# A change to a kernel

A Trainium2 kernel in raw Bass. Each change is traced through the code before it is run; then its result is given, and at the end why.

## The inputs

From the reference program:

~~~python
kernel_name = 'mk_early_fusion_d1_tok_img1024_r4_0dfabd'
~~~

The reference program's inputs, by name, type and shape:

~~~text
x: float32 [16, 3, 128, 128]
txt: float32 [16, 77, 256]
L0_tok_ln1_g: float32 [768]
L0_tok_ln1_b: float32 [768]
L0_tok_W: float32 [256, 768]
L0_tok_b: float32 [256]
L0_tok_ln2_g: float32 [256]
L0_tok_ln2_b: float32 [256]
L0_attn_wq: float32 [256, 256]
L0_attn_bq: float32 [256]
L0_attn_wk: float32 [256, 256]
L0_attn_bk: float32 [256]
L0_attn_wv: float32 [256, 256]
L0_attn_bv: float32 [256]
L0_attn_wp: float32 [256, 256]
L0_attn_bp: float32 [256]
L0_ffn_W1: float32 [8, 256, 512]
L0_ffn_b1: float32 [8, 512]
L0_ffn_W3: float32 [8, 256, 512]
L0_ffn_b3: float32 [8, 512]
L0_ffn_W2: float32 [8, 512, 256]
L0_ffn_b2: float32 [8, 256]
L0_ffn_Wg: float32 [256, 8]
L0_ffn_bg: float32 [8]
L0_ffn_Wf: float32 [256, 256]
L0_ffn_bf: float32 [256]
~~~

## The kernel

This version passes the check below. Parts that the changes do not touch are left out, as marked.

~~~python
import concourse.bass as bass
from concourse import mybir
from contextlib import ExitStack
from collections import namedtuple
import math
Step = namedtuple("Step", "j half quarter z x")
def early_fusion_block(nc, A, out):
    fp32 = mybir.dt.float32
    bf16 = mybir.dt.bfloat16
    fp16 = mybir.dt.float16
    ALU = mybir.AluOpType
    ACT = mybir.ActivationFunctionType
    AX = mybir.AxisListType
    P = 128
    B = 16
    C, PS = 3, 16
    G = 8
    IMG = G * G
    TXT = 77
    T = IMG + TXT
    TL = T - P
    N = B * T
    D = 256
    KD = D // P
    H, HD = 16, 16
    E, HID = 8, 512
    MH = HID // P
    NI = G
    NT = NI + (TXT + 7) // 8
    LAST = TXT - 8 * (NT - NI - 1)
    NP = NT * P
    EPS = 1e-5
    BIG = -1e30
    SCALE = HD ** -0.5
    FC = C * PS * PS // P
    QG = [(0, 0, 8), (0, 8, 8), (1, 0, 6), (1, 6, 5), (1, 11, 5), (2, 0, 16)]
    PART = [(0, IMG), (IMG, T - LAST), (T - LAST, T)]
    SROWS = 3 * HD
    TS = 160
    NS = 3
    WM = KD * HID
    WE = 2 * KD * HID + MH * D
    NST = (2 * N + E * (P - 1)) // P
    GG = [(0, 6), (6, 6), (12, 6)]
    GR = [(0, 12), (12, 6)]
    QR = H // KD * TL
    ORDER = list(range(NI, NT)) + list(range(NI))
    def tile_rows(i):
        return P if i < NT - 1 else B * LAST
    def flat_cols(v, g):
        part, b0, n = g
        return v.rearrange("p (b t) -> p b t", t=T)[:, b0:b0 + n, PART[part][0]:PART[part][1]]
    def tile_cols(v, g):
        part, b0, n = g
        if part == 0:
            return v[:, 0:NI * P].rearrange("p (w b hh) -> p b hh w", w=NI, b=B)[:, b0:b0 + n]
        if part == 1:
            return v[:, NI * P:(NT - 1) * P].rearrange("p (j b t) -> p b j t", b=B, t=8)[:, b0:b0 + n]
        o = (NT - 1) * P
        return v[:, o + LAST * b0:o + LAST * (b0 + n)].rearrange("p (b t) -> p b t", t=LAST)
    def tile_order(v, b, part):
        if part == 0:
            return v[:, :, 0:NI * P].rearrange("p k (w c) -> p k w c", c=P)[:, :, :, 8 * b:8 * b + 8].rearrange(
                "p k w hh -> p k hh w")
        if part == 1:
            return v[:, :, NI * P:(NT - 1) * P].rearrange("p k (j c) -> p k j c", c=P)[:, :, :, 8 * b:8 * b + 8]
        o = (NT - 1) * P + LAST * b
        return v[:, :, o:o + LAST]
    def dram_tile(v, i):
        if i < NI:
            return v[:, i:IMG:G, :]
        a = IMG + 8 * (i - NI)
        return v[:, a:min(a + 8, T), :]
    qk_dram = nc.dram_tensor("qk_scratch", (2, 2, D, N), fp16, kind="Internal").ap()
    x2_dram = nc.dram_tensor("x2_scratch", (NP, 2 * D), fp16, kind="Internal").ap()
    y_dram = nc.dram_tensor("y_scratch", (2 * NP + NST * P, D), fp32, kind="Internal").ap()
    v_dram = nc.dram_tensor("v_scratch", (B, T, 2 * H * (HD + 1)), fp16, kind="Internal").ap()
    ctx = ExitStack()
    with ctx:
        def sb(name, shape, dt=fp32):
            return ctx.enter_context(nc.sbuf_tensor(name, shape, dt))
        def sem(name):
            return ctx.enter_context(nc.semaphore(name))
# ... lines 84 to 92 left out
        before = sb("before", [P, P], bf16)
        jmask = sb("jmask", [P, 4])
        qsel = sb("qsel", [P, TL], fp16)
        bmask = sb("bmask", [P, H // KD])
        qtmp = sb("qtmp", [P, H // KD, TL])
        qsel2 = sb("qsel2", [P, TL])
        sel = sb("sel", [P, E, P], fp16)
        brow = sb("brow", [P, 2 * HID + D], fp16)
# ... lines 101 to 114 left out
        img = shared_a.rearrange("p (c y x) -> p c y x", c=C, y=PS)
        qk = shared_b.bitcast(fp16).rearrange("p (w s n) -> p w s n", w=4, s=2)
        xnT = shared_c[:, :].bitcast(fp16).rearrange("p (s k n) -> p s k n", s=2, k=KD)
        WU = WM // 2
        stage = sb("stage", [P, 2, WU])
        spare = weights[:, 21312:24576]
        SQ, SK = NS * H * TS // 2, NS * H * (T + 3) // 2
# ... lines 122 to 129 left out
        NB = 6
# ... lines 131 to 134 left out
        def ln1(f, w):
            k = NB + 4 * (f % C) + 2 * w + f // C
            return cols[:, k:k + 1]
# ... lines 138 to 140 left out
        BP, BF = range(2)
# ... lines 142 to 151 left out
        xn = sb("xn", [P, 2, D])
        vt = spare[:, 10 * D:10 * D + 2 * H * (HD + 1)].bitcast(fp16).rearrange("p (b s h d) -> p b s h d", b=2, s=2, h=H)
        Qs = arena[:, 0:SQ].bitcast(fp16).rearrange("p (z h t) -> p z h t", z=NS, h=H)
        Ks = arena[:, SQ:SQ + SK].bitcast(fp16).rearrange("p (z h t) -> p z h t", z=NS, h=H)
        def stack(t, b, heads, cols, first=0, end=P):
            return t[first:end, b % NS, heads, cols]
        pw = arena[:, SQ + SK:SQ + SK + H * P].bitcast(fp16).rearrange("p (s h q) -> p s h q", s=2, h=H)
        HQ = H // 4
# ... lines 160 to 162 left out
        VW = 2 * H * (HD + 1)
        Vm_flat = sb("Vm", [P, NS * VW], fp16)
        Vm = Vm_flat[:, :].rearrange("p (z s h d) -> p z s h d", z=NS, s=2, h=H)
        Vl = sb("Vl", [TL, NS, 2, H, HD + 1], fp16)
        mx = sb("mx", [P, 2, H])
        mxl = sb("mxl", [P, 4])
        mall = sb("mall", [P, 2, 2, H], fp16)
        mT = sb("mT", [2 * H, 2, T], fp16)
        pl_words = sb("pl", [P, 2 * H * TL])
        plw = sb("plw", [P, 2, 2, H, TL], fp16)
        shift = sb("shift", [P, 1])
        rd = sb("rd", [P, H])
# ... lines 175 to 188 left out
        def part_of(n, dt=fp32):
            a = at_word[0]
            at_word[0] += n
            return shared_c[:, a:a + n] if dt == fp32 else shared_c[:, a:a + n].bitcast(dt)
        NX = 4
# ... lines 194 to 197 left out
        sh = part_of(HID, fp16).rearrange("p (z n) -> p z n", z=2)
        sl = part_of(HID, fp16).rearrange("p (z n) -> p z n", z=2)
        yt = part_of(2 * D).rearrange("p (z d) -> p z d", z=2)
        gy = [t[:, 0:NT * D].rearrange("p (t d) -> p t d", t=NT) for t in (shared_c, arena)]
        fT = arena[:, X0:X0 + 2 * D].rearrange("p (z k n) -> p z k n", z=2, k=KD)
        NM = 4
        mt = arena[:, X0 + 2 * D:X0 + (2 + NM) * D].rearrange("p (z d) -> p z d", z=NM)
        ot = arena[:, X0 + (2 + NM) * D:X0 + (4 + NM) * D].rearrange("p (z d) -> p z d", z=2)
        i32 = mybir.dt.int32
        E0, EW = X0 + 9 * D, NT * E
        def per_expert(k, dt=fp32):
            t = arena[:, E0 + k * EW:E0 + (k + 1) * EW]
            return (t if dt == fp32 else t.bitcast(dt)[:, 0:EW]).rearrange("p (t e) -> p t e", e=E)
        lg, rk = per_expert(0), per_expert(1)
        chosen = per_expert(2, bf16)
        slots = per_expert(4)
        gs = sb("gs", [P, NT])
        CW = GR[0][1] * E * E
        cmp1, cmp2 = (Vm_flat[:, CW * k:CW * (k + 1)].bitcast(bf16).rearrange("p (t a b) -> p t a b", b=E, a=E) for k in range(2))
        pick = arena[:, E0 + 5 * EW:E0 + 7 * EW].rearrange("p (k t e) -> p k t e", k=2, t=NT)
        slot_f = sb("slot_f", [P, 2, NT])
        slot_i = sb("slot_i", [P, 2, NT], i32)
        tile_f = sb("tile_f", [P, 2, NT])
        tile_h = sb("tile_h", [P, 2, NT], fp16)
        place = sb("place", [P, 2, NT], fp16)
        jh = sb("jh", [P, NST], fp16)
        gate = sb("gate", [P, 2, NT])
        more = per_expert(3, bf16).rearrange("p t e -> p (t e)").rearrange("p (e t) -> p e t", e=E)
        tiles_of = sb("tiles_of", [P, E])
        before_e = pick[:, 0, 0:E, :]
        zero_dram = nc.dram_tensor("zero_scratch", (2, H, T), fp16, kind="Internal").ap()
        tbase = sb("tbase", [P, E])
        tend = sb("tend", [P, E])
        jge = attended[:, 0:NST * E].rearrange("p (j e) -> p j e", e=E)
        jcol = pl_words[:, 0:8 * NST].rearrange("p (r j) -> p r j", j=NST)
        src_i = sb("src_i", [P, NST], i32)
        dst_i = sb("dst_i", [P, NST], i32)
        tab = sb("tab", [1, NST], i32)
        ps = ctx.enter_context(nc.psum_tensor("ps", [P, 8 * 512], fp32))
        def bank(k, n=512):
            return ps[:, 512 * k:512 * k + n]
        s_ws = sem("wtok_in"); s_img = sem("image_in"); s_par = sem("params_in"); s_col = sem("columns_in"); s_row = sem("rows_in"); s_wt2 = sem("weights_in")
        s_txt = sem("text_in"); s_wf = sem("wf_in"); s_zero = sem("zeros_out"); s_vout = [sem("v_out0"), sem("v_out1")]; s_qkout = sem("qk_out")
        s_stack = [sem(f"stack_in{z}") for z in range(NS)]; s_v = [sem(f"values_in{z}") for z in range(NS)]; s_mrow = [sem("mrow_in0"), sem("mrow_in1")]
        s_we = [sem("expert_w_in0"), sem("expert_w_in1")]; s_out = [sem("out_done0"), sem("out_done1")]
        s_x2 = sem("x2_out"); s_xg = [sem(f"xg_in{z}") for z in range(NX)]; s_y = [sem("y_out0"), sem("y_out1")]
        s_gy = [sem(f"outputs_in{g}") for g in range(3)]
        c_const = sem("consts_ready"); c_id = sem("ident_ready"); c_i0 = sem("consts_step"); c_hb = sem("h_plus_bp"); c_hf = sem("h_plus_bf")
        c_w = sem("w_split"); c_x2l = sem("x2_lo"); c_br = sem("brow_step")
        d_ = sem("vector_steps"); d_h0 = sem("h_tail_zeroed")
        d_ve = sem("var_ready"); d_wg = sem("wT_scaled"); d_crow = sem("crow_ready")
        d_tok = sem("patch_normed"); d_emb = sem("embed_taken"); d_xn = sem("xn_ready"); d_xT = sem("xnT_lo"); d_w16 = sem("wqkv_lo"); d_v = sem("v_ready")
        d_lo = sem("qk_lo"); d_pl = sem("exp_lo"); d_bp = sem("bp_ready"); d_g = sem("image_scaled"); d_mx = sem("max_taken"); d_ml = sem("last_max_taken"); d_mc = sem("max_rows_split")
        d_mT = sem("mT_ready"); d_at = sem("attn_normed"); d_pr = sem("residual_measured"); d_r = sem("residual_added"); d_x2 = sem("xn2_ready")
        d_lg = sem("logits_shifted"); d_ch = sem("choice_ready");         d_tab = sem("table_ready"); d_oh = sem("pairs_marked"); d_xi = sem("rows_known")
        d_u = sem("u_ready"); d_sl = sem("s_lo"); d_sT = sem("sT_copied"); d_y = sem("y_ready")
        d_mt = sem("mixed_ready"); d_o = sem("o_ready")
        a_wt = sem("wT_copied"); a_sd = sem("std_ready"); a_tT = sem("patchT_copied"); a_xT = sem("xnT_copied")
        a_hi = sem("qk_hi"); a_vh = sem("v_hi"); a_w16 = sem("wqkv_hi"); a_ph = sem("exp_hi"); a_ex = sem("exp_done"); a_aT = sem("attnT_copied"); a_wh = sem("w_hi")
        a_x2 = sem("x2f_copied"); a_x2h = sem("x2_hi"); a_ge = sem("gate_exp"); a_xh = sem("x_hi"); a_t3 = sem("h3_copied")
        a_s = sem("silu_done"); a_sh = sem("s_hi"); a_b = sem("biases_copied"); a_m = sem("first_weighed"); a_fT = sem("mixT_copied")
        p_wt = sem("wT_done"); p_cr = sem("crow_done"); p_tT = sem("patchT_done"); p_emb = sem("embed_done")
        p_xT = sem("xnT_done"); p_v = sem("v_done"); p_qk = sem("qk_done"); p_S = sem("S_done"); p_St = sem("St_done")
        p_mT = sem("mT_done"); p_pv = sem("pv_done"); p_aT = sem("attnT_done"); p_pj = sem("proj_done")
        p_x2 = sem("x2T_done"); p_lg = sem("logits_done"); p_inv = sem("slots_inverted"); p_cnt = sem("counts_done")
        p_X = sem("xT_done"); p_H3 = sem("h3_done"); p_H1 = sem("h1_done"); p_T = sem("sT_done"); p_O = sem("y_done")
        p_b = sem("biasT_done"); p_bv = sem("bvWp_done"); p_fT = sem("mixT_done"); p_f = sem("final_done")
        NPAR = 9
        def at_least(eng, s, n):
            if not (isinstance(n, int) and n <= 0):
                eng.wait_ge(s, n)
        def step(j):
            return Step(j, j // 2, j // 4, j % 2, j % 4)
        def shifted_step(t, n):
            return Step(t.j + n, t.half + (t.z + n) // 2, t.quarter + (t.x + n) // 4, (t.z + n) % 2, (t.x + n) % 4)
        def over_tiles(eng, body):
            for j in range(3):
                body(step(j))
            with eng.Fori(0, (NST - 7) // 4) as i:
                for c in range(4):
                    body(Step(i * 4 + (3 + c), i * 2 + (3 + c) // 2, i + (3 + c) // 4, (3 + c) % 2, (3 + c) % 4))
            for j in range(NST - 4, NST):
                body(step(j))
        def is_step(t, *js):
            return isinstance(t.j, int) and t.j in js
        block = ctx.enter_context(nc.Block())
        def qk_bank(u):
            part, _, n = QG[u % len(QG)]
            m = PART[part][1] - PART[part][0]
            return bank(u % 4, n * m).rearrange("p (b t) -> p b t", b=n)
        @block.sync
        def _(sp):
            sp.dma_start(wtok[:, :, :], A["L0_tok_W"].rearrange("(m p) f -> p m f", p=P)).then_inc(s_ws, 16)
            for c in range(C):
                sp.dma_start(shared_a[:, 2048 * c:2048 * (c + 1)],
                             A["x"][:, c, :, :].rearrange("b (hh y) x -> b hh (y x)", y=PS)).then_inc(s_img, 16)
            sp.wait_ge(d_h0, 1)
            for j in range(NT - NI):
                i = NI + j
                sp.dma_start(h[0:tile_rows(i), i, :], A["txt"][:, 8 * j:min(8 * j + 8, TXT), :]).then_inc(s_txt, 16)
            for w, name in enumerate(("wq", "wk", "wv", "wp")):
                sp.dma_start(wqkv[:, w, :, :] if w < 3 else wp[:, :, :], A["L0_attn_" + name].rearrange("(k p) n -> p k n", p=P)).then_inc(s_wt2, 16)
            sp.dma_start(wg[:, :, :], A["L0_ffn_Wg"].rearrange("(k p) n -> p k n", p=P)).then_inc(s_wt2, 16)
            for n, i in enumerate(ORDER):
                sp.wait_ge(d_v, n + 1)
                sp.dma_start(dram_tile(v_dram, i), vt[0:tile_rows(i), n % 2, :, :, :].rearrange("p s h d -> p (s h d)")
                             ).then_inc(s_vout[n % 2], 16)
            sp.wait_ge(c_br, 4)
            sp.dma_start(zero_dram[:, :, :], Qs[SROWS:SROWS + 2, 0, :, 0:T]).then_inc(s_zero, 16)
            for w in range(4):
                sp.wait_ge(d_lo, len(QG) * (w + 1))
                for k in range(2):
                    sp.dma_start(qk_dram[w // 2, k, P * (w % 2):P * (w % 2) + P, :], qk[:, w, k, :]).then_inc(s_qkout, 16)
            sp.wait_ge(s_vout[0], 16 * (NT // 2))
            sp.wait_ge(s_vout[1], 16 * (NT // 2))
            sp.wait_ge(s_qkout, 16 * 8)
            sp.wait_ge(s_zero, 16)
            def load_stack(b):
                z = b % NS
                if b >= NS:
                    sp.wait_ge(p_St, 3 * (b - NS) + 3)
                    sp.dma_start(stack(Qs, b, slice(0, H), slice(0, T), SROWS, SROWS + 2), zero_dram[:, :, :]).then_inc(s_stack[z], 16)
                t0 = b * T
                for w, dst, parts in ((0, Qs, (0, 1, 0)), (1, Ks, (0, 0, 1))):
                    for r, s in enumerate(parts):
                        sp.dma_start(stack(dst, b, slice(0, H), slice(0, T), HD * r, HD * (r + 1)),
                                     qk_dram[w, s, :, t0:t0 + T].rearrange("(h d) t -> d h t", d=HD)
                                     ).then_inc(s_stack[z], 16)
                if b >= NS:
                    sp.wait_ge(p_pv, b - NS + 1)
                sp.dma_start(Vm[:, z, :, :, :].rearrange("p s h d -> p (s h d)"), v_dram[b, 0:P, :]).then_inc(s_v[z], 16)
                sp.dma_start(Vl[:, z, :, :, :].rearrange("p s h d -> p (s h d)"), v_dram[b, P:T, :]).then_inc(s_v[z], 16)
            def load_mrow(b):
                sp.wait_ge(d_mT, b + 1)
                sp.wait_ge(p_S, 3 * b + 3)
                sp.dma_start(stack(Qs, b, slice(0, H), slice(0, T), SROWS, SROWS + 2), mT[:, b % 2, :]).then_inc(s_mrow[b % 2], 16)
            load_stack(0)
            load_stack(1)
            load_mrow(0)
            load_stack(2)
            for b in range(B):
                if b + 1 < B:
                    load_mrow(b + 1)
                if b + NS < B:
                    load_stack(b + NS)
            sp.wait_ge(d_pl, 5 * B)
            sp.dma_start(wf[:, :, :], A["L0_ffn_Wf"].rearrange("(k p) n -> p k n", p=P)).then_inc(s_wf, 16)
            for g, (t0, n) in enumerate(GG):
                sp.wait_ge(c_x2l, g + 1)
                sp.dma_start(x2_dram[P * t0:P * (t0 + n), :].rearrange("(t p) n -> p t n", p=P),
                             x2hl[:, t0:t0 + n, :, :].rearrange("p t s d -> p t (s d)")).then_inc(s_x2, 16)
            sp.wait_ge(d_y, NST)
            sp.wait_ge(s_y[0], 16 * ((NST + 1) // 2))
            sp.wait_ge(s_y[1], 16 * (NST // 2))
            for g, (t0, n) in enumerate(GG):
                full = n if t0 + n < NT else n - 1
                for k in range(2):
                    o = NP * k + P * t0
                    sp.dma_start(gy[k][:, t0:t0 + full, :], y_dram[o:o + P * full, :].rearrange("(t p) d -> p t d", p=P)
                                 ).then_inc(s_gy[g], 16)
                    if full < n:
                        o += P * full
                        sp.dma_start(gy[k][0:tile_rows(NT - 1), NT - 1, :], y_dram[o:o + tile_rows(NT - 1), :]).then_inc(s_gy[g], 16)
            for i in range(NT):
                sp.wait_ge(d_o, i + 1)
                sp.dma_start(dram_tile(out, i), ot[0:tile_rows(i), i % 2, :]).then_inc(s_out[i % 2], 16)
            sp.wait_ge(s_out[0], 16 * (NT // 2))
            sp.wait_ge(s_out[1], 16 * (NT // 2))
        @block.gpsimd
        def _(pool):
            nc.gpsimd.memset(ones[:, :], 1.0)
            nc.gpsimd.memset(ident[:, :], 0.0).then_inc(c_i0, 1)
            pool.wait_ge(c_i0, 1)
            nc.gpsimd.affine_select(out=ident[:, :], in_=ident[:, :], compare_op=ALU.not_equal, fill=1.0, base=0,
                                    pattern=[[-1, P]], channel_multiplier=1).then_inc(c_id, 1)
            for k, name in ((BP, "L0_attn_bp"), (BF, "L0_ffn_bf")):
                pool.dma_start(rows_h[:, k, :], A[name].rearrange("(o n) -> o n", o=1).to_broadcast([P, D])).then_inc(s_par, 16)
            pool.dma_start(bg_row[:, :], A["L0_ffn_bg"].rearrange("(o n) -> o n", o=1).to_broadcast([P, E])).then_inc(s_par, 16)
            for p0 in (0, 32):
                for name, o, n in (("b1", 0, HID), ("b3", HID, HID), ("b2", 2 * HID, D)):
                    pool.dma_start(braw[p0:p0 + E, o:o + n], A["L0_ffn_" + name]).then_inc(s_par, 16)
            for t, v in ((identb, 0.0), (identh, 0.0), (mask_q, 0.0), (mask_k, 0.0), (mask_l, 0.0),
# ... lines 380 to 393 left out
            def select(t, op, fill, base, pattern, cm):
                return nc.gpsimd.affine_select(out=t, in_=t, compare_op=op, fill=fill, base=base, pattern=pattern,
                                               channel_multiplier=cm)
# ... lines 397 to 403 left out
            select(sel[:, :, :], ALU.not_equal, 1.0, 0, [[-1, E], [0, P]], 1)
            select(bmask[:, :], ALU.is_ge, 0.0, 0, [[-TL, H // KD]], 1)
            select(qtmp[:, :, :], ALU.not_equal, 1.0, 0, [[-TL, H // KD], [-1, TL]], 1)
            select(jmask[:, :], ALU.is_ge, 0.0, 0, [[-32, 4]], 1)
            select(qsel[:, :], ALU.not_equal, 1.0, 0, [[-1, TL]], 1)
            nc.gpsimd.tensor_copy(iota_f[:, :], iota_i[:, :]).then_inc(c_i0, 1)
            pool.wait_ge(c_i0, 3)
            select(sel[:, :, :], ALU.not_equal, 1.0, -32, [[-1, E], [0, P]], 1)
            select(bmask[:, :], ALU.is_ge, 0.0, TL - 1, [[TL, H // KD]], -1)
            nc.gpsimd.tensor_copy(posv[:, :], iota_f[:, 0:P])
            nc.gpsimd.tensor_copy(jh[:, :], jv)
            nc.gpsimd.tensor_scalar(place[:, 0, :], jv[:, 0:NT], 1.0, 1.0, ALU.mult, ALU.add)
            nc.gpsimd.tensor_scalar(place[:, 1, :], jv[:, 0:NT], 1.0, 1.0 + NT, ALU.mult, ALU.add)
            select(jmask[:, :], ALU.is_ge, 0.0, 31, [[32, 4]], -1)
            select(qsel[:, :], ALU.not_equal, 1.0, -32, [[-1, TL]], 1).then_inc(c_i0, 1)
            pool.wait_ge(c_i0, 4)
            select(qsel[:, :], ALU.not_equal, 1.0, -64, [[-1, TL]], 1).then_inc(c_i0, 1)
            pool.wait_ge(c_i0, 5)
            select(qsel[:, :], ALU.not_equal, 1.0, -96, [[-1, TL]], 1).then_inc(c_const, 1)
            pool.wait_ge(s_par, 16 * NPAR)
            nc.gpsimd.tensor_copy(brow[0:E, :], braw[0:E, :]).then_inc(c_br, 1)
# ... lines 425 to 429 left out
            pool.wait_ge(p_emb, NI)
            nc.gpsimd.memset(Qs, 0.0)
            nc.gpsimd.memset(Ks, 1.0).then_inc(c_br, 1)
            pool.wait_ge(d_xn, NT)
            pool.wait_ge(d_bp, 1)
            nc.gpsimd.tensor_tensor(h[:, :, :], h[:, :, :], rows_h[:, BP:BP + 1, :].to_broadcast([P, NT, D]), ALU.add).then_inc(c_hb, 1)
            def load_w(u):
                m = u // 2
                w = A["L0_ffn_W" + "132"[m % 3]][m // 3].rearrange("(k p) n -> p k n", p=P)
                k = w.shape[1] // 2
                pool.dma_start(stage[:, u % 2, :].rearrange("p (k n) -> p k n", k=k), w[:, k * (u % 2):k * (u % 2 + 1), :]
                               ).then_inc(s_we[u % 2], 16)
# ... lines 442 to 451 left out
            def gather(j):
                pool.indirect_dma_start(out=xg[:, j % NX, :], out_offset=None, in_=x2_dram[:, :],
                                        in_offset=bass.IndirectOffsetOnAxis(ap=src_i[:, j:j + 1], axis=0)).then_inc(s_xg[j % NX], 16)
            for g, (t0, n) in enumerate(GG):
                pool.wait_ge(a_x2h, g + 1)
                nc.gpsimd.tensor_tensor(x2hl[:, t0:t0 + n, 1, :], xn2[:, t0:t0 + n, :], x2hl[:, t0:t0 + n, 0, :], ALU.subtract
# ... lines 458 to 472 left out
        def _(act):
            for w, name in enumerate(("L0_tok_ln1_g", "L0_tok_ln1_b")):
                act.dma_start(lnraw[2 * w:2 * w + 2, :], A[name].rearrange("(hf n) -> hf n", hf=2)).then_inc(s_col, 16)
            for w, name in enumerate(("L0_attn_bq", "L0_attn_bk", "L0_attn_bv")):
                act.dma_start(bqkv_raw[2 * w:2 * w + 2, :], A[name].rearrange("(m p) -> m p", p=P)).then_inc(s_col, 16)
            for k, name in ((BTOK, "L0_tok_b"), (G2, "L0_tok_ln2_g"), (B2, "L0_tok_ln2_b")):
# ... lines 479 to 483 left out
            nc.scalar.copy(cols[:, :], bank(3)[:, 256:256 + NB + 4 * C]).then_inc(a_b, 1)
            for k, (lo, hi) in enumerate(((0, 2), (2, NI))):
                act.wait_ge(d_ve, k + 1)
                nc.scalar.activation(sd[:, lo:hi], ve[:, lo:hi], ACT.Sqrt).then_inc(a_sd, 1)
# ... lines 488 to 499 left out
            def values_hi(n):
                act.wait_ge(p_v, n + 1)
                if n >= 2:
                    act.wait_ge(s_vout[n % 2], 16 * (n // 2))
                m = tile_rows(ORDER[n])
                nc.scalar.copy(vt[0:m, n % 2, 0, :, 0:HD], bank(6 + n % 2, D)[0:m, :].rearrange("p (h d) -> p h d", h=H)).then_inc(a_vh, 1)
            act.wait_ge(c_const, 1)
            for n, i in enumerate(ORDER):
                if n == 2:
                    act.wait_ge(d_ve, 4)
# ... lines 510 to 520 left out
            for u in range(4 * len(QG)):
                w, g = u // len(QG), QG[u % len(QG)]
                act.wait_ge(p_qk, u + 1)
                nc.scalar.activation(flat_cols(qk[:, w, 0, :], g), qk_bank(u), ACT.Identity,
                                     bias=bqk[:, w:w + 1]).then_inc(a_hi, 1)
            def keep_attended(b):
                act.wait_ge(p_aT, b + 1)
                o = bank(7, KD * T).rearrange("p (k t) -> p k t", k=KD)
                nc.scalar.copy(tile_order(aT, b, 0), o[:, :, 0:IMG].rearrange("p k (hh w) -> p k hh w", w=G))
                nc.scalar.copy(tile_order(aT, b, 1), o[:, :, IMG:T - LAST].rearrange("p k (j t) -> p k j t", t=8))
                nc.scalar.copy(tile_order(aT, b, 2), o[:, :, T - LAST:T]).then_inc(a_aT, 1)
            for b in range(B):
                for hf in range(2):
                    act.wait_ge(p_St, 3 * b + hf + 1)
                    for q in range(2):
                        if 4 * b + 2 * hf >= 2:
                            act.wait_ge(d_pl, 5 * b + 2 * hf + q - 1 if hf else 5 * b - 2 + q)
                        nc.scalar.activation(pm[q], bank(2 + q), ACT.Exp, bias=shift[:, 0:1], scale=SCALE).then_inc(a_ex, 1)
                    if b and not hf:
                        act.wait_ge(p_pv, b)
                    for q in range(2):
                        act.wait_ge(a_ex, 5 * b + 2 * hf + q + 1)
                        nc.scalar.copy(pw[:, 0, HQ * (2 * hf + q):HQ * (2 * hf + q + 1), :].rearrange("p h q -> p (h q)"), pm[q]
                                       ).then_inc(a_ph, 1)
                act.wait_ge(p_St, 3 * b + 3)
                if b:
                    act.wait_ge(d_pl, 5 * b)
                nc.scalar.activation(pl_words[:, 0:H * TL], bank(4, H * TL), ACT.Exp, bias=shift[:, 0:1], scale=SCALE)
                nc.scalar.activation(pl_words[0:TL, H * TL:2 * H * TL], ps[0:TL, 2048 + H * TL:2048 + 2 * H * TL],
                                     ACT.Exp, bias=shift[0:TL, 0:1], scale=SCALE).then_inc(a_ex, 1)
                act.wait_ge(a_ex, 5 * b + 5)
                nc.scalar.copy(plw[:, 0, :, :, :].rearrange("p k h q -> p (k h q)"), pl_words[:, :]).then_inc(a_ph, 1)
# ... lines 553 to 559 left out
            def norm_root(g):
                t0, n = GG[g]
                act.wait_ge(d_ve, 6 + g)
                nc.scalar.activation(sd[:, t0:t0 + n], ve[:, t0:t0 + n], ACT.Sqrt).then_inc(a_sd, 1)
# ... lines 564 to 583 left out
            def take_x(t):
                act.wait_ge(p_X, t.j + 1)
                at_least(act, p_H1, t.j - 1)
                nc.scalar.copy(xt[:, t.z, :, :, :].rearrange("p s k n -> p (s k n)"), bank(3, D).bitcast(fp16)).then_inc(a_xh, 1)
            def expert(t):
                act.wait_ge(p_H3, t.j + 1)
                at_least(act, d_u, t.j)
                nc.scalar.copy(t3, bank(0)).then_inc(a_t3, 1)
                if not is_step(t, NST - 1):
                    take_x(shifted_step(t, 1))
                act.wait_ge(d_u, t.j + 1)
                at_least(act, d_sl, t.j - 1)
                nc.scalar.activation(ss[:, t.z, :], uu, ACT.Silu).then_inc(a_s, 1)
                act.wait_ge(a_s, t.j + 1)
                at_least(act, p_T, t.j - 1)
                nc.scalar.copy(sh[:, t.z, :], ss[:, t.z, :]).then_inc(a_sh, 1)
            take_x(step(0))
            over_tiles(act, expert)
            def weigh_first(i):
                act.wait_ge(s_gy[i // 6], 64 if i // 6 == 2 else 32)
                if i >= NM:
                    act.wait_ge(p_fT, i - NM + 1)
                m = tile_rows(i)
                nc.scalar.activation(mt[0:m, i % NM, :], gy[0][0:m, i, :], ACT.Copy, scale=gate[0:m, 0, i:i + 1]).then_inc(a_m, 1)
# ... lines 608 to 618 left out
        def _(dve):
            V = nc.vector
            steps = [0]
            def link(ins):
                steps[0] += 1
                ins.then_inc(d_, 1)
                dve.wait_ge(d_, steps[0])
            V.memset(h[:, NT - 1, :], 0.0).then_inc(d_h0, 1)
            dve.wait_ge(s_img, 16 * C)
            def patch_stats(lo, hi, wait):
                for i in range(lo, hi):
                    for c in range(C):
                        last = V.bn_stats(st[:, i, c, :], img[:, c, :, PS * i:PS * (i + 1)])
                link(last)
                for i in range(lo, hi):
                    last = V.bn_aggr(mv[:, i, :], st[:, i, :, :].rearrange("p a b -> p (a b)"))
                link(last)
                V.tensor_scalar(ve[:, lo:hi], mv[:, lo:hi, 1], EPS, None, ALU.add).then_inc(d_ve, 1)
                dve.wait_ge(a_sd, wait)
                link(V.reciprocal(rstd[:, lo:hi], sd[:, lo:hi]))
            def patch_norm(i):
                if i >= 2:
                    dve.wait_ge(p_tT, i - 1)
                V.tensor_scalar(tokn[:, i % 2, :].rearrange("p (c y x) -> p c y x", c=C, y=PS),
                                img[:, :, :, PS * i:PS * (i + 1)],
                                mv[:, i, 0:1], rstd[:, i:i + 1], ALU.subtract, ALU.mult).then_inc(d_tok, 1)
            def take_embed(i):
                dve.wait_ge(p_emb, i + 1)
                link(V.tensor_tensor(h[:, i, :], bank(i % 2, D), crow[:, :], ALU.add))
                V.bn_stats(st[:, i, 0, :], h[:, i, :]).then_inc(d_emb, 1)
            def norm_begin(lo, hi):
                for i in range(lo, hi):
                    last = V.bn_aggr(mv[:, i, :], st[:, i, 0, :])
                link(last)
                V.tensor_scalar(ve[:, lo:hi], mv[:, lo:hi, 1], EPS, None, ALU.add).then_inc(d_ve, 1)
            def norm_end(lo, hi, wait):
                dve.wait_ge(a_sd, wait)
                link(V.reciprocal(rstd[:, lo:hi], sd[:, lo:hi]))
# ... lines 657 to 667 left out
            link(V.tensor_tensor(crow[:, :], bank(3, D), rows[:, BTOK, :], ALU.add))
            dve.wait_ge(s_txt, 16 * (NT - NI))
            for i in range(NI):
                if i + 2 < NI:
# ... lines 672 to 683 left out
            def take_v(n):
                dve.wait_ge(a_vh, n + 1)
                m = tile_rows(ORDER[n])
                V.tensor_tensor(vt[0:m, n % 2, 1, :, 0:HD], bank(6 + n % 2, D)[0:m, :].rearrange("p (h d) -> p h d", h=H),
                                vt[0:m, n % 2, 0, :, 0:HD], ALU.subtract).then_inc(d_v, 1)
            def block_norm(n):
                i = ORDER[n]
                if n >= 2:
                    dve.wait_ge(p_xT, n - 1)
                V.tensor_scalar(xn[:, n % 2, :], h[:, i, :], mv[:, i, 0:1], rstd[:, i:i + 1],
                                ALU.subtract, ALU.mult).then_inc(d_xn, 1)
            def image_norms(n):
# ... lines 696 to 698 left out
                if n == 1:
# ... lines 700 to 702 left out
                    link(last)
                half = slice(0, NI // 2) if n % 2 == 0 else slice(NI // 2, NI)
                if n in (2, 3):
                    V.tensor_tensor(h[:, half, :], h[:, half, :], rows[:, G2:G2 + 1, :].to_broadcast([P, NI // 2, D]), ALU.mult).then_inc(d_g, 1)
# ... lines 707 to 717 left out
            def take_xT(n):
                dve.wait_ge(a_xT, n + 1)
                i, m = ORDER[n], tile_rows(ORDER[n])
                V.tensor_tensor(xnT[:, 1, :, P * i:P * i + m], bank(4 + n % 2, D).rearrange("p (k t) -> p k t", k=KD)[:, :, 0:m],
                                xnT[:, 0, :, P * i:P * i + m], ALU.subtract).then_inc(d_xT, 1)
# ... lines 723 to 732 left out
            for u in range(4 * len(QG)):
                w, g = u // len(QG), QG[u % len(QG)]
                dve.wait_ge(a_hi, u + 1)
                V.scalar_tensor_tensor(out=flat_cols(qk[:, w, 1, :], g), in0=qk_bank(u), scalar=bqk[:, w:w + 1],
                                       in1=flat_cols(qk[:, w, 0, :], g), op0=ALU.add, op1=ALU.subtract).then_inc(d_lo, 1)
            dve.wait_ge(p_bv, 1)
            dve.wait_ge(s_par, 16 * NPAR)
# ... lines 740 to 766 left out
            def normalise(b):
                dve.wait_ge(p_pv, b + 1)
                main = bank(5, H * (HD + 1)).rearrange("p (h d) -> p h d", h=H)
                rest = bank(6, H * (HD + 1))[0:QR, :].rearrange("p (k h d) -> p k h d", k=KD, d=HD + 1)
                V.reciprocal(rd[:, :], main[:, :, HD])
                link(V.reciprocal(rdl[0:QR, :], rest[:, :, 0, HD]))
                if b:
                    dve.wait_ge(p_aT, b)
                V.tensor_tensor(at[:, :, :], main[:, :, 0:HD], rd[:, :].unsqueeze(2).to_broadcast([P, H, HD]), ALU.mult)
                for k in range(KD):
                    last = V.scalar_tensor_tensor(out=atl[0:QR, k, :].rearrange("p (h d) -> p h d", d=HD), in0=rest[:, k, :, 0:HD],
                                                  scalar=rdl[0:QR, k:k + 1],
                                                  in1=bmask[0:QR, :].unsqueeze(2).to_broadcast([QR, H // KD, HD]),
                                                  op0=ALU.mult, op1=ALU.mult)
                last.then_inc(d_at, 1)
            def exp_lo(b, u):
                dve.wait_ge(a_ph, 5 * b + u + 1)
                if u < 4:
                    hs = slice(HQ * u, HQ * (u + 1))
                    V.tensor_tensor(pw[:, 1, hs, :].rearrange("p h q -> p (h q)"), pm[u % 2],
                                    pw[:, 0, hs, :].rearrange("p h q -> p (h q)"), ALU.subtract).then_inc(d_pl, 1)
                else:
                    V.tensor_tensor(plw[:, 1, :, :, :].rearrange("p k h q -> p (k h q)"), pl_words[:, :],
                                    plw[:, 0, :, :, :].rearrange("p k h q -> p (k h q)"), ALU.subtract).then_inc(d_pl, 1)
# ... lines 791 to 809 left out
            def residual_stats(i):
                dve.wait_ge(d_r, i + 1)
                V.bn_stats(st[:, i, 0, :], h[:, i, :]).then_inc(d_pr, 1)
            for g, (t0, n) in enumerate(GG):
                for i in range(t0, t0 + n):
                    dve.wait_ge(p_pj, i + 1)
# ... lines 816 to 823 left out
                for i in range(t0, t0 + n):
                    V.tensor_scalar(xn2[:, i, :], h[:, i, :], mv[:, i, 0:1], rstd[:, i:i + 1],
                                    ALU.subtract, ALU.mult).then_inc(d_x2, 1)
            for g, (t0, n) in enumerate(GR):
                t1 = t0 + n
                ln = lg[:, t0:t1, :]
# ... lines 830 to 871 left out
            M = 2 * NT
# ... lines 873 to 882 left out
            for m in range(M):
                V.tensor_scalar(pos_of[:, m, :], posv[:, :], slot_f[:, m // NT, m % NT:m % NT + 1], None, ALU.is_equal).then_inc(d_oh, 1)
            one = slice(0, 1)
            link(V.tensor_tensor(jge[one, :, :], jv[one, :].unsqueeze(2).to_broadcast([1, NST, E]),
                                 tend[one, :].unsqueeze(1).to_broadcast([1, NST, E]), ALU.is_ge))
# ... lines 888 to 904 left out
            def split_s(t):
                dve.wait_ge(a_sh, t.j + 1)
                at_least(dve, p_T, t.j - 1)
                V.tensor_tensor(sl[:, t.z, :], ss[:, t.z, :], sh[:, t.z, :], ALU.subtract).then_inc(d_sl, 1)
            def keep_sT(t):
                dve.wait_ge(p_T, t.j + 1)
                at_least(dve, p_O, t.j - 1)
                V.tensor_copy(sT[:, t.z, :, :, :].rearrange("p s m n -> p (s m n)"), bank(2).bitcast(fp16)).then_inc(d_sT, 1)
            def take_y(t):
                dve.wait_ge(p_O, t.j + 1)
                at_least(dve, s_y[t.z], t.half * 16)
                V.tensor_copy(yt[:, t.z, :], bank(4 + t.z, D)).then_inc(d_y, 1)
            def expert(t):
                if not is_step(t, 0):
                    keep_sT(shifted_step(t, -1))
                dve.wait_ge(a_t3, t.j + 1)
                dve.wait_ge(p_H1, t.j + 1)
                at_least(dve, a_s, t.j)
                V.tensor_tensor(uu, bank(1), t3, ALU.mult).then_inc(d_u, 1)
                if not is_step(t, 0):
                    take_y(shifted_step(t, -1))
                split_s(t)
# ... lines 927 to 930 left out
            def finish(i):
                dve.wait_ge(p_f, i + 1)
                if i >= 2:
                    dve.wait_ge(s_out[i % 2], 16 * (i // 2))
                m = tile_rows(i)
                V.tensor_tensor(ot[0:m, i % 2, :], bank(2 + i % 2, D)[0:m, :], h[0:m, i, :], ALU.add).then_inc(d_o, 1)
            def weigh_second(i):
                m = tile_rows(i)
                dve.wait_ge(a_m, i + 1)
                V.scalar_tensor_tensor(out=mt[0:m, i % NM, :], in0=gy[1][0:m, i, :], scalar=gate[0:m, 1, i:i + 1],
                                       in1=mt[0:m, i % NM, :], op0=ALU.mult, op1=ALU.add).then_inc(d_mt, 1)
# ... lines 942 to 948 left out
        def _(pe):
            mm = nc.tensor.matmul
            TERMS = ((0, 0), (0, 1), (1, 0))
# ... lines 952 to 967 left out
            def bias_through_weights():
                pe.wait_ge(d_wg, 2 * FC)
                for f in range(FC):
                    last = mm(bank(3, D), ones[:, :], wTb[:, f, :], start=(f == 0), stop=(f == FC - 1))
                last.then_inc(p_cr, 1)
            def embed(i):
                pe.wait_ge(a_tT, i + 1)
                if i >= 2:
                    pe.wait_ge(d_emb, i - 1)
                for f in range(FC):
                    ch = f * P
                    last = mm(bank(i % 2, D), tT[:, i % 2, ch:ch + P], wTg[:, f, :], start=(f == 0), stop=(f == FC - 1))
                last.then_inc(p_emb, 1)
# ... lines 981 to 995 left out
            def values(n):
                i = ORDER[n]
                pe.wait_ge(d_xT, n + 1)
                if n >= 2:
                    pe.wait_ge(d_v, n - 1)
                r = tile_rows(i)
                for k in range(KD):
                    for x, y in TERMS:
                        last = mm(bank(6 + n % 2, D)[0:r, :], xnT[:, x, k, P * i:P * i + r], w16[:, y, 2, k, :],
                                  start=(k + x + y == 0), stop=(k == KD - 1 and x == 1))
                last.then_inc(p_v, 1)
# ... lines 1007 to 1035 left out
            def scores(b, part):
                z = b % NS
                if part == 0:
                    pe.wait_ge(s_stack[z], 16 * (6 + 7 * (b // NS)))
                if part:
                    pe.wait_ge(d_mx, 2 * b + part)
# ... lines 1042 to 1065 left out
            def shifted(b, part):
# ... lines 1067 to 1070 left out
                if part < 2:
                    for q in range(2):
# ... lines 1073 to 1076 left out
                        last = mm(bank(2 + q), identb[:, :], mask_k[:, :].unsqueeze(1).to_broadcast([P, 4, P]), start=False, stop=True)
                    last.then_inc(p_St, 1)
                    return
                for hd in range(H):
# ... lines 1081 to 1086 left out
                last = mm(o, identb[0:TL, 0:TL], mask_k[0:TL, 0:TL].unsqueeze(1).to_broadcast([TL, H, TL]), start=False, stop=True)
                last.then_inc(p_St, 1)
            def maxrows(b):
                pe.wait_ge(d_mc, b + 1)
                if b >= 2:
                    pe.wait_ge(d_at, b - 1)
                o = bank(5)[0:2 * H, 512 - T:512]
                mm(o[:, 0:P], mall[:, 0, :, :].rearrange("p s h -> p (s h)"), identh[:, :], start=True, stop=True)
                mm(o[:, P:T], mall[:, 1, :, :].rearrange("p s h -> p (s h)"), qsel[:, :], start=True, stop=True).then_inc(p_mT, 1)
            def weigh_main(b):
# ... lines 1097 to 1099 left out
                pe.wait_ge(d_mT, min(b + 2, B))
                pe.wait_ge(s_v[z], 32 * (b // NS + 1))
                main = bank(5, H * (HD + 1)).rearrange("p (h d) -> p h d", h=H)
                for hd in range(H):
# ... lines 1104 to 1108 left out
            def weigh_rest(b):
                z = b % NS
                HK = H // KD
                pe.wait_ge(d_pl, 5 * b + 5)
                for k in range(KD):
                    o = bank(6)[0:QR, HK * (HD + 1) * k:HK * (HD + 1) * (k + 1)]
                    hs = slice(HK * k, HK * (k + 1))
                    for x, y in TERMS:
                        mm(o, plw[:, x, 0, hs, :].rearrange("p h q -> p (h q)"),
                           Vm[:, z, y, hs, :].rearrange("p h d -> p (h d)"), start=(x + y == 0), stop=False)
                        last = mm(o, plw[0:TL, x, 1, hs, :].rearrange("p h q -> p (h q)"),
                                  Vl[:, z, y, hs, :].rearrange("p h d -> p (h d)"), start=False, stop=(x == 1))
                last.then_inc(p_pv, 1)
            def attended(b):
                pe.wait_ge(d_at, b + 1)
                if b:
                    pe.wait_ge(a_aT, b)
                o = bank(7, KD * T).rearrange("p (k t) -> p k t", k=KD)
                for k in range(KD):
                    tr(o[:, k, 0:P], at[:, :, :].rearrange("p h d -> p (h d)")[:, P * k:P * (k + 1)], ident[:, :])
                    last = mm(o[:, k, P:T], atl[0:QR, k, :], qsel2[0:QR, :], start=True, stop=True)
                last.then_inc(p_aT, 1)
# ... lines 1131 to 1155 left out
            def project(i):
                if i >= 4:
                    pe.wait_ge(d_r, i - 3)
                m = tile_rows(i)
                for k in range(KD):
                    last = mm(bank((0, 1, 6, 7)[i % 4], D)[0:m, :], aT[:, k, P * i:P * i + m], wp[:, k, :], start=(k == 0),
                              stop=(k == KD - 1))
                last.then_inc(p_pj, 1)
            def logits(i):
                pe.wait_ge(a_x2, i + 1)
                g = i // GR[0][1]
                c = E * (i - GR[g][0])
                for k in range(KD):
                    last = mm(bank(4 + g)[:, c:c + E], x2f[:, i % 2, k, :], wg[:, k, :], start=(k == 0),
                              stop=(k == KD - 1))
                last.then_inc(p_lg, 1)
            def rows_of(g):
                pe.wait_ge(d_ch, g + 1)
                o = bank(6, (NT + 1) * E).rearrange("p (t e) -> p t e", e=E)
                t0, n = GR[g]
                for i in range(t0, t0 + n):
                    m = tile_rows(i)
                    mm(o[:, i, :], before[0:m, :], chosen[0:m, i, :], start=(i == 0), stop=False)
                    last = mm(o[:, i + 1:NT + 1, :], onesb[0:m, :], chosen[0:m, i, :].unsqueeze(1).to_broadcast([m, NT - i, E]),
                              start=False, stop=(i == NT - 1))
                if g == len(GR) - 1:
                    last.then_inc(p_cnt, 1)
            def norm_logits(g):
                t0, n = GG[g]
                for i in range(t0, t0 + n):
                    pe.wait_ge(d_x2, i + 1)
                    if i >= 2:
                        pe.wait_ge(a_x2, i - 1)
                    for k in range(KD):
                        last = tr(bank(2 + i % 2)[:, P * k:P * (k + 1)], xn2[:, i, P * k:P * (k + 1)], ident[:, :])
                    last.then_inc(p_x2, 1)
                    if i:
                        logits(i - 1)
# ... lines 1194 to 1209 left out
            def transpose_x(t):
                pe.wait_ge(s_xg[t.x], t.quarter * 16 + 16)
                for c in range(2 * KD):
                    last = tr(bank(3, D).bitcast(fp16)[:, P * c:P * (c + 1)], xg[:, t.x, P * c:P * (c + 1)], identh[:, :])
                last.then_inc(p_X, 1)
            def hidden(o, e, w, z, done):
                mm(o, sel[:, bass.ds(e, 1), :].rearrange("p e n -> p (e n)"), brow[:, HID * w:HID * (w + 1)], start=True, stop=False)
                for k in range(KD):
                    c = KD * HID * w + HID * k
                    for x, s in ((0, 0), (0, 1), (1, 0)):
                        last = mm(o, xt[:, z, x, k, :], wres[:, s, bass.ds(e, 1), c:c + HID].rearrange("p e n -> p (e n)"),
                                  start=False, stop=(k == KD - 1 and x == 1))
                last.then_inc(done, 1)
            def transpose_s(t):
                pe.wait_ge(d_sl, t.j + 1)
                at_least(pe, d_sT, t.j)
                for s, src in enumerate((sh, sl)):
                    for m in range(MH):
                        o = P * (MH * s + m)
                        last = tr(bank(2).bitcast(fp16)[:, o:o + P], src[:, t.z, P * m:P * (m + 1)], identh[:, :])
                last.then_inc(p_T, 1)
            def expert_out(t, e):
                pe.wait_ge(d_sT, t.j + 1)
                at_least(pe, d_y, t.j - 1)
                o = bank(4 + t.z, D)
                mm(o, sel[:, bass.ds(e, 1), :].rearrange("p e n -> p (e n)"), brow[:, 2 * HID:2 * HID + D], start=True, stop=False)
                for m in range(MH):
                    c = 2 * KD * HID + D * m
                    for x, s in ((0, 0), (0, 1), (1, 0)):
                        last = mm(o, sT[:, t.z, x, m, :], wres[:, s, bass.ds(e, 1), c:c + D].rearrange("p e n -> p (e n)"),
                                  start=False, stop=(m == MH - 1 and x == 1))
                last.then_inc(p_O, 1)
            def expert_of(t):
                return pe.value_load(tab[0:1, bass.ds(t.j, 1)], min_val=0, max_val=E - 1)
# ... lines 1244 to 1268 left out
            expert_out(step(NST - 1), held["last"])
            pe.wait_ge(s_wf, 16)
            def final(i):
                pe.wait_ge(a_fT, i + 1)
                if i >= 2:
                    pe.wait_ge(d_o, i - 1)
                m = tile_rows(i)
                for k in range(KD):
                    last = mm(bank(2 + i % 2, D)[0:m, :], fT[:, i % 2, k, 0:m], wf[:, k, :], start=(k == 0), stop=(k == KD - 1))
                last.then_inc(p_f, 1)
# ... lines 1279 to 1290 left out
_INS = ['x', 'txt', 'L0_tok_ln1_g', 'L0_tok_ln1_b', 'L0_tok_W', 'L0_tok_b', 'L0_tok_ln2_g', 'L0_tok_ln2_b',
# ... lines 1292 to 1294 left out
def kernel(**inputs):
# ... lines 1296 to 1301 left out
    for name in _INS:
        a = _np.ascontiguousarray(inputs[name])
        arrays[f"in_{name}"] = a
        args[name] = nc.dram_tensor(f"in_{name}", a.shape, _mybir.dt.from_np(a.dtype), kind="ExternalInput").ap()
    out = nc.dram_tensor("out_0", (16, 141, 256), _mybir.dt.float32, kind="ExternalOutput").ap()
# ... lines 1307 to 1310 left out
~~~

## The check

Each version is built for the chip and then run in the instruction-level simulator with its race detector on. The run must end, and the outputs must be finite and agree with the reference within bounds. A version can fail by a data race, a semaphore race, a deadlock, NaN or inf, wrong values, a read of memory that it has not written, or a refusal by the build. The simulator fills memory that was never written with NaN and refuses most reads of bytes that still belong to an earlier tile.

## Change 1, to the kernel above

~~~diff
--- before.py
+++ after.py
@@ -237,7 +237,7 @@
         def bank(k, n=512):
             return ps[:, 512 * k:512 * k + n]
         s_ws = sem("wtok_in"); s_img = sem("image_in"); s_par = sem("params_in"); s_col = sem("columns_in"); s_row = sem("rows_in"); s_wt2 = sem("weights_in")
-        s_txt = sem("text_in"); s_wf = sem("wf_in"); s_zero = sem("zeros_out"); s_vout = [sem("v_out0"), sem("v_out1")]; s_qkout = sem("qk_out")
+        s_txt = sem("text_in"); s_wf = sem("wf_in"); s_zero = sem("zeros_out"); s_vout = [sem("v_out0"), sem("v_out1")]; s_qkout = [sem("q_out"), sem("k_out")]
         s_stack = [sem(f"stack_in{z}") for z in range(NS)]; s_v = [sem(f"values_in{z}") for z in range(NS)]; s_mrow = [sem("mrow_in0"), sem("mrow_in1")]
         s_we = [sem("expert_w_in0"), sem("expert_w_in1")]; s_out = [sem("out_done0"), sem("out_done1")]
         s_x2 = sem("x2_out"); s_xg = [sem(f"xg_in{z}") for z in range(NX)]; s_y = [sem("y_out0"), sem("y_out1")]
@@ -304,37 +304,46 @@
                              ).then_inc(s_vout[n % 2], 16)
             sp.wait_ge(c_br, 4)
             sp.dma_start(zero_dram[:, :, :], Qs[SROWS:SROWS + 2, 0, :, 0:T]).then_inc(s_zero, 16)
+            def load_side(b, w):
+                for r, s in enumerate(((0, 1, 0), (0, 0, 1))[w]):
+                    sp.dma_start(stack((Qs, Ks)[w], b, slice(0, H), slice(0, T), HD * r, HD * (r + 1)),
+                                 qk_dram[w, s, :, b * T:(b + 1) * T].rearrange("(h d) t -> d h t", d=HD)
+                                 ).then_inc(s_stack[b % NS], 16)
+            def load_values(b):
+                z = b % NS
+                sp.dma_start(Vm[:, z, :, :, :].rearrange("p s h d -> p (s h d)"), v_dram[b, 0:P, :]).then_inc(s_v[z], 16)
+                sp.dma_start(Vl[0:TL, z, :, :, :].rearrange("p s h d -> p (s h d)"), v_dram[b, P:T, :]).then_inc(s_v[z], 16)
+            def load_stack(b):
+                sp.wait_ge(p_St, 3 * (b - NS) + 3)
+                sp.dma_start(stack(Qs, b, slice(0, H), slice(0, T), SROWS, SROWS + 2), zero_dram[:, :, :]).then_inc(s_stack[b % NS], 16)
+                load_side(b, 0)
+                load_side(b, 1)
+                sp.wait_ge(p_pv, b - NS + 1)
+                load_values(b)
             for w in range(4):
+                if w == 3:
+                    sp.wait_ge(s_qkout[0], 16 * 4)
+                    load_side(0, 0)
+                    load_side(1, 0)
                 sp.wait_ge(d_lo, len(QG) * (w + 1))
                 for k in range(2):
-                    sp.dma_start(qk_dram[w // 2, k, P * (w % 2):P * (w % 2) + P, :], qk[:, w, k, :]).then_inc(s_qkout, 16)
+                    sp.dma_start(qk_dram[w // 2, k, P * (w % 2):P * (w % 2) + P, :], qk[:, w, k, :]).then_inc(s_qkout[w // 2], 16)
             sp.wait_ge(s_vout[0], 16 * (NT // 2))
             sp.wait_ge(s_vout[1], 16 * (NT // 2))
-            sp.wait_ge(s_qkout, 16 * 8)
+            load_values(0)
+            load_values(1)
+            load_side(2, 0)
             sp.wait_ge(s_zero, 16)
-            def load_stack(b):
-                z = b % NS
-                if b >= NS:
-                    sp.wait_ge(p_St, 3 * (b - NS) + 3)
-                    sp.dma_start(stack(Qs, b, slice(0, H), slice(0, T), SROWS, SROWS + 2), zero_dram[:, :, :]).then_inc(s_stack[z], 16)
-                t0 = b * T
-                for w, dst, parts in ((0, Qs, (0, 1, 0)), (1, Ks, (0, 0, 1))):
-                    for r, s in enumerate(parts):
-                        sp.dma_start(stack(dst, b, slice(0, H), slice(0, T), HD * r, HD * (r + 1)),
-                                     qk_dram[w, s, :, t0:t0 + T].rearrange("(h d) t -> d h t", d=HD)
-                                     ).then_inc(s_stack[z], 16)
-                if b >= NS:
-                    sp.wait_ge(p_pv, b - NS + 1)
-                sp.dma_start(Vm[:, z, :, :, :].rearrange("p s h d -> p (s h d)"), v_dram[b, 0:P, :]).then_inc(s_v[z], 16)
-                sp.dma_start(Vl[:, z, :, :, :].rearrange("p s h d -> p (s h d)"), v_dram[b, P:T, :]).then_inc(s_v[z], 16)
+            sp.wait_ge(s_qkout[1], 16 * 4)
             def load_mrow(b):
                 sp.wait_ge(d_mT, b + 1)
                 sp.wait_ge(p_S, 3 * b + 3)
                 sp.dma_start(stack(Qs, b, slice(0, H), slice(0, T), SROWS, SROWS + 2), mT[:, b % 2, :]).then_inc(s_mrow[b % 2], 16)
-            load_stack(0)
-            load_stack(1)
+            load_side(0, 1)
+            load_side(1, 1)
             load_mrow(0)
-            load_stack(2)
+            load_side(2, 1)
+            load_values(2)
             for b in range(B):
                 if b + 1 < B:
                     load_mrow(b + 1)
~~~

### Trace

1. The diff, in order.
   - Semaphores: `s_qkout` changes from one semaphore to a list `[q_out, k_out]`.
   - New helper `load_side(b, w)`: three DMAs from `qk_dram[w]` into rows 0..47 of `Qs` or `Ks`, slot b%3, incrementing `s_stack[b % NS]`.
   - New helper `load_values(b)`: two DMAs from `v_dram` into `Vm` and `Vl`, incrementing `s_v[z]`. `Vl` is now indexed `0:TL`.
   - `load_stack(b)` loses its `if b >= NS` guards and is composed of the helpers.
   - Store loop: at w == 3, a wait on `s_qkout[0]`, then `load_side(0, 0)` and `load_side(1, 0)`. Stores increment `s_qkout[w // 2]`.
   - After the `s_vout` waits: `load_values(0)`, `load_values(1)`, `load_side(2, 0)`, then the `s_zero` wait and the `s_qkout[1]` wait.
   - Start-up: `load_side(0, 1)`, `load_side(1, 1)`, `load_mrow(0)`, `load_side(2, 1)`, `load_values(2)`.

2. `s_qkout` values. The store loop issues two DMAs per w. Trips w=0 and w=1 give four DMAs of 16 on `s_qkout[0]`, total 64. Trips w=2 and w=3 give 64 on `s_qkout[1]`. The waits are `sp.wait_ge(s_qkout[0], 16 * 4)` and `sp.wait_ge(s_qkout[1], 16 * 4)`, each the full total. The Trainium skill's DMA page warns that two DMAs sharing a semaphore can meet a partial count out of order. Here each threshold needs every increment that the semaphore ever receives, so no partial mixture can satisfy it. All printed uses of the old scalar name are converted.

3. Is Q data in DRAM before `load_side(0, 0)` reads it? It reads `qk_dram[0, s, :, 0:141]`, all 256 rows for s in (0,1,0). The writers are w=0 (rows 0..127) and w=1 (rows 128..255), each for k=0 and k=1. These are exactly the four DMAs counted in `s_qkout[0]`, and the wait stands directly before the loads. `load_side(1, 0)` (columns 141..281) and `load_side(2, 0)` (columns 282..422) are behind the same wait on the same sequencer. While those reads are in flight, the w=3 stores write `qk_dram[1, ...]`, and w=2's stores do too. The first index differs, so the bytes are disjoint.

4. Can the w=3 wait block? At that point w=0 and w=1 stores have been issued after `d_lo` reached 6 and 12, and a DMA needs nothing further from SP. The wait therefore ends. Delaying SP's next `d_lo` wait holds back no compute in the printed Q/K loops: ACT waits on `p_qk`, DVE on `a_hi`. No cycle appears.

5. Is the destination `Qs` free that early? `Qs` is `arena[:, 0:SQ]`. Pool runs `memset(Qs, 0.0)` and `memset(Ks, 1.0).then_inc(c_br, 1)` after `pool.wait_ge(p_emb, NI)`, and SP has `sp.wait_ge(c_br, 4)` before the helpers. Four is the number that the zero-row store already relies on to read `Qs`. Could the increment on the `Ks` memset leave the preceding `Qs` memset uncovered? Both span all 128 partitions, and each Q7 core handles its own partitions in order; the instruction completes only when all eight cores have drained. So a completed `Ks` memset implies the `Qs` one before it. The old stack loads had just the same cover, `c_br`, with more time elapsed; the cover itself is a real one. Any other tenant of those bytes would already be overwritten by the memsets, whose zero and one rows have to survive until the scores.

6. Does the early Q load collide with the zero-row store? That store reads `Qs[SROWS:SROWS + 2, 0, :, 0:T]`, partitions 48 and 49 of slot 0. `load_side(0, 0)` writes partitions 0..15, 16..31 and 32..47. The partitions are disjoint, so the missing `s_zero` wait before it does no harm. The first SP write to partitions 48..49 is `load_mrow(0)`, after `sp.wait_ge(s_zero, 16)`. The reader of `zero_dram`, `load_stack(3)`, is later still.

7. K side. `load_side(0, 1)` reads `qk_dram[1, s]` for s in (0,0,1). Its writers are the four DMAs of w=2 and w=3, and `s_qkout[1]` at 64 is waited for before it. `load_side(1, 1)` and `load_side(2, 1)` follow that wait. The tuple `((0, 1, 0), (0, 0, 1))[w]` gives the old part lists, and `(Qs, Ks)[w]` the old destinations.

8. Stack counts. PE waits `s_stack[z]` for `16 * (6 + 7 * (b // NS))`. For b=0: three DMAs from each side, 96, matching 16*6. The early Q loads bring 48 and cannot meet 96 alone. For b=3: one zero-row DMA plus six, 112 more, total 208 = 16*13. For b=15: 16*(6+35)=656 = 96 + 5*112. Increments of b=3 are issued only after `p_St` reaches 3, which follows PE's own wait for b=0. Thus no later increment fills an earlier wait.

9. Values. `load_values(0)` and `load_values(1)` read `v_dram` behind `s_vout[0]` and `s_vout[1]` at 16*9 each. The loop over ORDER has 18 trips, nine per semaphore, so these are full totals and all of `v_dram` is written. Destinations `Vm` and `Vl` are their own tensors. Is anything earlier living there? The printed aliases `cmp1` and `cmp2` belong to the router stage. The move is small as well: SP has passed `d_lo` at 24 before `load_values(0)`, so it only moves ahead of DMA completion waits. Some alias lines are left out and settle nothing here.

10. Value counts. PE waits `s_v[z]` for `32 * (b // NS + 1)`. Slots 0, 1 and 2 get 32 each from the start-up calls. `load_stack(3)` adds 32 to slot 0 after `p_pv` reaches 1. b=15 gives slot 0 a total of 192 = 32*6. `Vl` has TL = 13 partitions, and `v_dram[b, 128:141]` has 13 rows, so `0:TL` is the same operand.

11. Unguarded `load_stack`. Remaining calls are `load_stack(b + NS)` with b from 0 to 12, hence arguments 3..15. Thresholds start at `p_St` 3 and `p_pv` 1. The removed guards were true for every one of these, and order inside is unchanged: zero rows, Q, K, then values.

12. Start-up ordering and deadlock. `load_mrow(0)` waits `d_mT` 1 and `p_S` 3, which need batch 0's scores. Stacks 0 and 1 are fully issued before it, as before. `weigh_main(0)` waits for `d_mT` 2, which needs batch 1's scores and stack 1. Both are available. Stack 2's K side follows `load_mrow(0)`, the position of the old `load_stack(2)`, while its Q side is earlier. Slot 2 has no earlier reader. The unprinted parts of scores, shifted and weigh_main are not judged here.

13. Do removed waits leave reuse of `shared_b` uncovered? The old combined wait ensured that stores out of `qk` had landed before any stack load. Now `s_stack[0]` can reach 96 only through `load_side(0, 1)`, issued after `s_qkout[1]` reaches 64 and, on the same sequencer, after `s_qkout[0]` and `s_zero`. PE's first score keeps the same transitive cover. `s_v` can fire sooner, but printed `weigh_main` also waits on `d_mT`, after scores, so it releases nothing early.

14. Weighing. No fault was found. The riskiest new access is `load_side(0, 0)` inside the store loop, reading fresh Q scratch and writing `Qs` early. It is closed by `sp.wait_ge(s_qkout[0], 16 * 4)` for the source and `sp.wait_ge(c_br, 4)` for the destination, with disjoint partitions against the zero-row store. The remaining doubt is an unseen alias or an unseen user of the old name. The forecast is a pass.

Verdict before the run: it passes the check (chance of passing: 92 in 100).

### Result

The version passed the check.

## Why change 1 passed

A near version failed with a semaphore race:

~~~text
SemaphoreRace: SP (I-120) waits for semaphore $111 qk_out >= 64, which can be met by SP (I-111) (incremented it to 16), SP (I-112) (incremented it to 32), SP (I-114) (incremented it to 48), SP (I-115) (incremented it to 64) and also by SP (I-114) (incremented it to 48), SP (I-115) (incremented it to 64), SP (I-117) (incremented it to 80), SP (I-118) (incremented it to 96): on hardware the wait may pass after either.
~~~

From that version to this one:

~~~diff
--- before.py
+++ after.py
@@ -238,5 +238,5 @@
             return ps[:, 512 * k:512 * k + n]
         s_ws = sem("wtok_in"); s_img = sem("image_in"); s_par = sem("params_in"); s_col = sem("columns_in"); s_row = sem("rows_in"); s_wt2 = sem("weights_in")
-        s_txt = sem("text_in"); s_wf = sem("wf_in"); s_zero = sem("zeros_out"); s_vout = [sem("v_out0"), sem("v_out1")]; s_qkout = sem("qk_out")
+        s_txt = sem("text_in"); s_wf = sem("wf_in"); s_zero = sem("zeros_out"); s_vout = [sem("v_out0"), sem("v_out1")]; s_qkout = [sem("q_out"), sem("k_out")]
         s_stack = [sem(f"stack_in{z}") for z in range(NS)]; s_v = [sem(f"values_in{z}") for z in range(NS)]; s_mrow = [sem("mrow_in0"), sem("mrow_in1")]
         s_we = [sem("expert_w_in0"), sem("expert_w_in1")]; s_out = [sem("out_done0"), sem("out_done1")]
@@ -323,10 +323,10 @@
             for w in range(4):
                 if w == 3:
-                    sp.wait_ge(s_qkout, 16 * 4)
+                    sp.wait_ge(s_qkout[0], 16 * 4)
                     load_side(0, 0)
                     load_side(1, 0)
                 sp.wait_ge(d_lo, len(QG) * (w + 1))
                 for k in range(2):
-                    sp.dma_start(qk_dram[w // 2, k, P * (w % 2):P * (w % 2) + P, :], qk[:, w, k, :]).then_inc(s_qkout, 16)
+                    sp.dma_start(qk_dram[w // 2, k, P * (w % 2):P * (w % 2) + P, :], qk[:, w, k, :]).then_inc(s_qkout[w // 2], 16)
             sp.wait_ge(s_vout[0], 16 * (NT // 2))
             sp.wait_ge(s_vout[1], 16 * (NT // 2))
@@ -335,5 +335,5 @@
             load_side(2, 0)
             sp.wait_ge(s_zero, 16)
-            sp.wait_ge(s_qkout, 16 * 8)
+            sp.wait_ge(s_qkout[1], 16 * 4)
             def load_mrow(b):
                 sp.wait_ge(d_mT, b + 1)
~~~

The riskiest place is `load_side(0, 0)` at w == 3, which reads `qk_dram[0]` while later stores are already in flight. Stores for w=0, 1 and 2 are issued before the wait: six DMAs, 96 in increments.

In the near version all six raised one `qk_out`. The message shows the wait for 64 being met by I-111, I-112, I-114 and I-115, the Q stores, or by I-114, I-115 with I-117 and I-118. The last two are likely the w=2 stores. The wait therefore does not prove that the w=0 stores landed, so the load could read stale Q scratch. The Trainium skill's DMA page supports this: DMAs of one issuing engine do not complete in order, and increments of two in-flight DMAs on one semaphore can fill a count early.

This version keeps the pairs apart with `.then_inc(s_qkout[w // 2], 16)`. `s_qkout[0]` receives four increments of 16 in all, so `sp.wait_ge(s_qkout[0], 16 * 4)` needs every Q store. `sp.wait_ge(s_qkout[1], 16 * 4)` needs every K store. The original kernel was safe with one semaphore, because its sole wait, `16 * 8`, was the full total of eight stores. The rule comes from the message and the skill page.

The trace in hindsight. The forecast was right. Step 2 decided it: each threshold equals everything its semaphore ever receives, 4 × 16 = 64, and it cites the partial-count warning. Step 3 ties the wait to the four Q writers, though it does not spell out that the w=2 stores are already in flight at the wait, which is what lets a wait for 64 on one shared semaphore be met before the w=0 stores have landed in full. Steps 8 and 10 recount correctly: 96, 208 and 656 on the stack semaphores, 192 on slot 0 of the values. Steps 5, 9 and 12 lean on left-out lines: the Pool increments of `c_br`, aliases of `Vm`, and the scores and weighing code. The pass settles those doubts for the simulator only; no chip run is shown.

To carry over. When a wait is moved ahead of later DMA stores that share its semaphore, check what is already in flight there: the threshold must need every increment issued by then that is not ordered after the increments it counts, or the groups need separate semaphores.
